# A change to a kernel

A Trainium2 kernel in raw Bass. Each change is traced through the code before it is run; then its result is given, and at the end why.

## The inputs

The reference program's inputs, by name, type and shape:

~~~text
x: float32 [8192, 64]
adj: float32 [8192, 8192]
L0_gnn_W: float32 [2, 128, 64]
L1_gnn_weight: float32 [64, 64]
L1_gnn_bias: float32 [64]
L2_gnn_u: float32 [8192, 64]
L3_gnn_W: float32 [64, 128]
~~~

## The kernel

This version passes the check below. Parts that the changes do not touch are left out, as marked.

~~~python
import concourse.bass as bass
from concourse import mybir
from contextlib import ExitStack
N = 8192
F = 64
P = 128
BLOCK = 512
NB = N // BLOCK
TPB = BLOCK // P
SQUARE = 32
QUARTERS = P // SQUARE
SQUARES = BLOCK // SQUARE
HALF = BLOCK // 2
NT = N // P
SWEEPS = 5
GROUP = 4
# ... lines 17 to 24 stand in the diff
FILLS = {2: (1, 1, 3, 1, 1, 1), 4: (3, 1, 2, 1, 0, 0)}
FILL_DOWN = (1, 3, 4, 5, 6, 2, 7, 8, 9)
REUSED_WITHIN = 12
RETAINED = ((NB - 1, NB - 4), (NB - 1, NB - 3), (NB - 1, NB - 2), (NB - 1, NB - 1), (NB - 2, NB - 2))
FILL_LAST = tuple((NB - 1, j) for j in range(NB - 5, NB))
# ... lines 30 to 47 stand in the diff
FIRST_CONSTS = 2
LATER_CONSTS = 6
CONSTS_AT = 3
class Row:
    def __init__(self, r):
        self.r = r
        self.sweep = r // NB + 1
        at = r % NB
# ... lines 56 to 59 left out
        self.single = {1: [*range(i + 1, NB), i], 3: [] if i else [i], 5: [*range(i, -1, -1)]}.get(self.sweep, [])
        self.double = {1: [*range(max(0, i - 2), i)], 2: [*range(NB - 1, i, -1)], 3: [*range(i)], 4: [*range(NB - 1, i, -1)]}\
            .get(self.sweep, [])
        self.sevens = []
        if self.sweep in SEVEN_SWEEPS and len(self.double) > SEVENS_OVER:
            first, end = PLAIN_FIRST, len(self.double) - PLAIN_END.get((self.sweep, i), 1)
            between = first + SEVENS_BEFORE_PLAIN
            self.sevens = [j for n, j in enumerate(self.double) if first <= n < end and n != between]
ROWS = [Row(r) for r in range(SWEEPS * NB)]
ROW_OF = {(row.sweep, row.i): row for row in ROWS}
class Block:
    def __init__(self, number, row, j, kind, first, last):
        self.number, self.row, self.j, self.kind, self.first, self.last = number, row, j, kind, first, last
        self.seven = kind == "double" and j in row.sevens
def make_plan():
    plan, count = [], [0]
    def extend(steps):
        for step in steps:
            if callable(step):
                step()
            else:
                plan.append(step)
    def blocks(row, js, kind, at=None):
        for n, j in enumerate(js):
            extend((at or {}).get(n, []))
            whole = {"single": row.single, "double": row.double}.get(kind, js)
            plan.append(("block", Block(count[0], row, j, kind, j == whole[0], j == whole[-1])))
            count[0] += 1
        extend((at or {}).get(len(js), []))
    def late(sweep, i, js, taken=True):
        blocks(ROW_OF[sweep, i], js, "late")
        taking = ("added", plan[-1][1])
        if taken:
            plan.append(taking)
        return taking
# ... lines 95 to 97 left out
    def row_of(row, post_at, hoisted=False, between=None):
        n_single = 0 if hoisted else len(row.single)
        total = n_single + len(row.double)
        before = [("post", ROWS[row.r - 1])] if row.r % NB or row.sweep == SWEEPS else []
        if row.double:
            post_at = min(post_at, total - 1)
        at = {n: [] for n in range(total + 1)}
        if n_single == 0:
            at[0].append(("first", row))
        if row.own:
            at[min(1, n_single)].append(("turn", row))
        at[min(post_at, total)] += before
        for n in range(1, total + 1):
# ... lines 111 to 118 stand in the diff
            at[total].append(("doubles", row))
            if n_single:
                blocks(row, row.single, "single", {n: at[n] for n in range(n_single)})
            blocks(row, row.double, "double", {n - n_single: at[n] for n in range(n_single, total + 1)})
        else:
            blocks(row, row.single, "single", at)
    def upwards(sweep, between=None):
        bottom, before = ROW_OF[sweep, NB - 1], ROW_OF[sweep - 1, NB - 1]
        fill = [*FILL_UP[sweep]]
        fills = FILLS[sweep]
        def fill_with(n, taken=True):
            takings = []
            for _ in range(n):
                i = fill.pop()
                takings.append(late(sweep, i, [i], taken))
            return takings
        taking = late(sweep, NB - 2, [NB - 2], False)
# ... lines 136 to 138 left out
        plan.extend(takings[:2])
        late(sweep, NB - 1, [NB - 1])
# ... lines 141 to 143 left out
        plan.extend(takings[2:])
        takings = fill_with(fills[1], False)
        if bottom.own:
            plan.extend(takings)
        plan.append(("post", bottom))
        if not bottom.own:
            plan.extend(takings)
        fill_with(fills[2])
        for i in range(NB - 2, -1, -1):
            row = ROW_OF[sweep, i]
            if i >= NB - 4:
                plan.append(("first", row))
                turning = [("turn", row)] if row.own else []
                if i == NB - 2:
                    plan.extend(turning)
                if i < NB - 2 and fills[NB - i]:
                    takings = fill_with(fills[NB - i], False)
                    plan.append(("post", ROWS[row.r - 1]))
                    plan.extend(takings)
                    plan.extend(turning)
                    if i == NB - 3:
                        fill_with(fills[NB - i + 1])
                    blocks(row, row.double, "double")
                else:
                    blocks(row, row.double, "double", {1: [("post", ROWS[row.r - 1])] if i < NB - 2 else []})
                plan.append(("doubles", row))
            else:
                row_of(row, 1, between=between)
    def downwards(row):
        if row.sweep == 3 and row.i >= 1 and row.i - 1 not in FILL_UP[4] and row.i - 1 not in TURN:
            late(4, row.i - 1, [row.i - 1])
    for row in ROWS[:NB]:
# ... lines 176 to 179 left out
        for n, j in enumerate(row.single):
            plan.append(("block", Block(count[0], row, j, "single", n == 0, n == len(row.single) - 1)))
            count[0] += 1
            if n == (at_first if row.r else NB // 2):
                if row.r:
                    plan.append(("post", ROWS[row.r - 1]))
# ... lines 186 to 190 left out
        if row.double:
            blocks(row, row.double, "double")
            plan.append(("doubles", row))
        downwards(row)
    upwards(2)
    first, second, third = ROWS[2 * NB: 2 * NB + 3]
    fill = [*FILL_DOWN]
    late(3, fill[0], [fill[0]])
    plan.append(("post", ROWS[2 * NB - 1]))
    takings = [late(3, i, [i], False) for i in fill[1:4]]
    plan.extend(takings[:2])
    blocks(first, first.single, "single")
    plan.append(("first", first))
    plan.extend(takings[2:])
    taking = late(3, fill[4], [fill[4]], False)
    plan.append(("post", first))
    plan.append(taking)
    for i in fill[5:8]:
        late(3, i, [i])
    blocks(second, second.double, "double")
    plan.append(("doubles", second))
    downwards(second)
    plan.append(("post", second))
    blocks(third, third.double[:1], "double")
    late(3, fill[8], [fill[8]])
    blocks(third, third.double[1:], "double")
    plan.append(("doubles", third))
    downwards(third)
    for row in ROWS[2 * NB + 3: 3 * NB]:
# ... lines 220 to 223 left out
    unturned = [*ROWS[4 * NB:]]
    def of_sweep_5(i, n):
        done = i + 1 if n >= READY_AT else i + 2
        def some():
            due[0] += 1 / SHARE
            ready = {k: [j for j in js if j >= done and (k, j) not in FILL_LAST] for k, js in open_blocks.items()}
            while due[0] >= TOGETHER and any(ready.values()):
                k = max(ready, key=lambda k: (min(len(ready[k]), TOGETHER), max([0, *ready[k]]), k))
                js = ready.pop(k)[:TOGETHER]
                due[0] -= len(js)
                open_blocks[k] = [j for j in open_blocks[k] if j not in js]
# ... lines 235 to 241 stand in the diff
    unposted = [ROWS[4 * NB - 1]]
    for row in ROWS[4 * NB:]:
        row.single = open_blocks[row.i]
        steps = []
        if row.i == NB - 1 or row.i == NB - 2 or row.i % 2:
            steps = [("post", of) for of in unposted]
            unposted = []
        unposted.append(row)
        if len(row.single) == 1:
            blocks(row, row.single, "single")
            plan.append(("first", row))
            plan.extend(steps)
        else:
            blocks(row, row.single, "single", {1: steps})
# ... lines 256 to 260 left out
        if row.i == 13:
            plan.extend(("scale", of) for of in unturned)
        if row.i == 9:
            plan.extend(("turn", of) for of in unturned)
        if row.i == 5:
            plan.extend(("turn_rest", of) for of in unturned)
    for row in unposted:
        plan.append(("post", row))
    return plan
# ... lines 270 to 276 stand in the diff
            steps.append(("close_below", of))
# ... lines 278 to 302 stand in the diff
BLOCKS = [block for what, block in PLAN if what == "block"]
ADDED = [last for what, last in PLAN if what in ("added", "added_both")]
def sums_in(b):
    i, j = b.row.i, b.j
    aside = j >= NB - ASIDE_ABOVE.get(i, 0) if j > i else i == j >= ASIDE_DIAGONAL
    if j > i:
        return "above" if b.kind == "double" and b.row.sweep == 4 and not aside \
            else "aside" if b.kind == "double" and b.row.sweep == 2 and aside else None
    if aside:
        return "aside" if b.kind == "late" and b.row.sweep == 3 else None
    return "below" if b.row.sweep == 1 and b.kind != "late" else None
PARTS = ("below", "above", "aside")
DEGREE_BLOCKS = [b for b in BLOCKS if sums_in(b)]
DEGREE_OF = {(part, i): [b for b in DEGREE_BLOCKS if b.row.i == i and sums_in(b) == part] for part in PARTS for i in range(NB)}
LATER_ROWS = [i for rows in FOLDED_LATER.values() for i in rows]
DEGREE_GROUPS = [*DEGREES_AT.values(), DEGREES_LAST]
def folded_at_once(part, i):
    return not (part == "below" and i in LATER_ROWS or part == "above" and i == 0)
def make_folds():
    folds = []
    for what, of in PLAN:
        if what == "block" and of in DEGREE_BLOCKS:
            part = sums_in(of)
            if of is DEGREE_OF[part, of.row.i][-1] and folded_at_once(part, of.row.i):
                folds.append((part, of.row.i))
        elif what == "close_below":
            folds.extend(("below", i) for i in FOLDED_LATER[of.i])
        elif what == "close_upper":
# ... lines 331 to 333 left out
def folded_with(rows):
    return max(n + 1 for n, (_, i) in enumerate(FOLDS) if rows[0] <= i < rows[1])
def degree_group(row):
    if row.sweep == SWEEPS:
        return len(DEGREE_GROUPS) - 1
    return [*DEGREES_AT].index(row.i)
class Load:
    def __init__(self, first):
        self.uses, self.slot, self.turn = [first], None, None
def make_loads():
    loads, of, latest = [], [], {}
    for b in BLOCKS:
        at = b.row.i, b.j
        load = latest.get(at)
# ... lines 348 to 355 left out
def place_loads(loads):
    opened = max(b.number for b in BLOCKS if b.seven)
    free = {slot: -1 if slot >= SHARED else opened for slot in range(SLOTS)}
    turns = {slot: 0 for slot in range(SLOTS)}
    for load in loads:
        first = load.uses[0].number
        slot = min((slot for slot in free if free[slot] < first), key=lambda slot: (free[slot], slot))
        load.slot, load.turn = slot, turns[slot]
        turns[slot] += 1
        free[slot] = load.uses[-1].number
LOADS, LOAD_OF = make_loads()
place_loads(LOADS)
SHIFTED = [row for row in ROWS if row.sweep in (2, 4)]
SEVEN_ROWS = [row for row in ROWS if row.sevens]
# ... lines 370 to 376 stand in the diff
    return sum(bool(row.single or not row.double) for row in ROWS[: r + 1])
def turned_by_tensor(row):
    return row.sweep == 2 and row.i == NB - 1
def closed_by_tensor(row):
    return row.sweep != 4 or row.i > NB - 4
def posts(r):
    return sum(closed_by_tensor(row) for row in ROWS[: r + 1])
def rows_turned_back(r):
    return sum(not closed_by_tensor(row) for row in ROWS[: r + 1])
def rows_with_own(r):
    return sum(turned_by_tensor(row) for row in ROWS[: r + 1])
def rows_in_squares(r):
    return sum(row.own and not turned_by_tensor(row) for row in ROWS[: r + 1])
def added_to(row):
    return max([n + 1 for n, last in enumerate(ADDED) if last.row is row], default=0)
# ... lines 392 to 394 left out
def make_places():
    singles = {bank: [] for bank in SINGLE}
    for n, (what, of) in enumerate(PLAN):
        if what == "block" and of.kind == "single" and of.first:
            singles[SINGLE[of.row.r % 2]].append((n, of.row.r))
        elif what == "block" and of.seven and of.j == of.row.sevens[0]:
            for bank in SINGLE:
                singles[bank].append((n, of.row.r))
    taken = {of.r: n for n, (what, of) in enumerate(PLAN) if what == "first" and not of.sevens or what == "mixed"}
    place_of, before, last, first = {}, {}, {}, None
    for n, (what, of) in enumerate(PLAN):
        choices = SPARE
        if what == "block" and of.kind in ("early", "late"):
# ... lines 408 to 411 left out
            use, key = ("added", of), PLAN[first][1].number
            if of.kind == "late":
                choices = SPARE + [bank for bank in SINGLE
                                   if all(taken[r] < first if at < first else at > n + IDLE_FOR for at, r in singles[bank])]
        elif what == "turn" and turned_by_tensor(of) or what == "degree":
            use, key = (what, of), (what, of.r)
        elif what == "block" and of.kind == "single" and of.first:
            use, key, choices = ("single", of.row), ("single", of.row.r), [SINGLE[of.row.r % 2]]
        elif what == "block" and of.seven and of.j == of.row.sevens[0]:
# ... lines 421 to 423 left out
        elif what == "mixed":
# ... lines 425 to 428 left out
        bank = min(choices, key=lambda bank: last.get(bank, (-1,))[0])
        place_of[key] = bank
        if use[0] == "added":
            place_of["taken", of.number] = bank
        before[key] = [last[bank][1]] if bank in last else []
# ... lines 434 to 436 left out
def make_begun():
    begun, fresh, held_over, count = set(), set(), {}, 0
    for what, of in PLAN:
        if what in ("added", "added_both"):
            for sweep in (1, 2) if what == "added_both" else (of.row.sweep,):
                if (sweep, of.row.i) not in begun:
                    fresh.add(("added", count, sweep))
                begun.add((sweep, of.row.i))
            count += 1
        elif what == "doubles":
            if (of.sweep + 1, of.i) not in begun:
                fresh.add(("doubles", of.r, of.sweep + 1))
            begun.add((of.sweep + 1, of.i))
        elif what == "first":
# ... lines 451 to 453 left out
def gnn_kernel(nc, adj, x, w_both, w_own, bias, u, identity, ones, out):
# ... lines 455 to 458 left out
    with ctx:
        def sb(name, shape):
            return ctx.enter_context(nc.sbuf_tensor(name, shape, f32))
        def bank(name):
            return ctx.enter_context(nc.psum_tensor(name, [P, BLOCK], f32))
        def sem(name):
            return ctx.enter_context(nc.semaphore(name))
# ... lines 466 to 470 left out
        store = sb("store", [P, SLOTS * SLOT])
        operand = sb("operand", [P, NT, 2 * F])
        partial = sb("partial", [P, NB, BLOCK])
        resid = sb("resid", [P, NT, F])
        w_stack = sb("w_stack", [P, SWEEPS, F])
        bias_sb = sb("bias_sb", [P, F])
        ident = sb("ident", [P, P])
        fold_sb = sb("fold_sb", [P, P])
        lane = sb("lane", [P, SQUARE])
        stack = sb("stack", [P, 2, BLOCK])
        scaled = sb("scaled", [P, 2, TPB, F])
        deg_part = sb("deg_part", [P, 2 * BLOCK])
        deg_quarter = sb("deg_quarter", [P, len(PARTS), NB, SQUARES])
        deg_plus = sb("deg_plus", [P, NB, TPB])
        rdeg = sb("rdeg", [P, NT])
        keep = sb("keep", [P, TPB, F])
        for_layer = sb("for_layer", [P, 2, TPB, F])
        tanh_out = for_layer
        u_in = for_layer
        centred = sb("centred", [P, GROUP, F])
        by_node = sb("by_node", [P, TPB, F])
        stats = sb("stats", [P, 2, GROUP, 6])
        moments = sb("moments", [P, 2, GROUP, 2])
# ... lines 494 to 500 stand in the diff
            return banks[name][n]
        mixing = scaled[:, :, :, :].rearrange("p s t f -> p (s t f)")
        def inside(at, *dims):
# ... lines 504 to 510 stand in the diff
        def operand_sums(sweep, j):
            at = SUMS * 3 * BLOCK + sums_place(sweep, j) * 4 * 2 * F
            return [store[:, at + n * 2 * F:at + (n + 1) * 2 * F].rearrange("p (t f) -> p t f", t=2) for n in range(4)]
        def below(i):
            return store[:, i * BLOCK:(i + 1) * BLOCK]
        loaded = [sem(f"loaded{i}") for i in range(SLOTS)]
        x_loaded = [sem(f"x_loaded{i}") for i in range(len(X_LOADS))]
# ... lines 518 to 521 left out
        eps_set = sem("eps_set")
# ... lines 523 to 539 left out
        sums_ready = sem("sums_ready")
        natural_taken = sem("natural_taken")
        deg_taken = sem("deg_taken")
        var_ready = sem("var_ready")
        first_ready = sem("first_ready")
        norm_ready = sem("norm_ready")
# ... lines 546 to 548 left out
        squares_ready = sem("squares_ready")
        tanh_ready = sem("tanh_ready")
        sd_ready = sem("sd_ready")
# ... lines 552 to 560 left out
        def data_of(b):
            at = LOAD_OF[b.number].slot * SLOT
            return store[:, at:at + SLOT]
        def wait_loaded(wait_ge, b):
            load = LOAD_OF[b.number]
            wait_ge(loaded[load.slot], 16 * (load.turn + 1))
        def wait_saved(wait_ge, r):
# ... lines 568 to 570 left out
            sevens = sum(row.r <= r for row in SEVEN_ROWS)
            if r >= NB and rows_with_doubles(r) > first + sevens:
                wait_ge(partial_saved, rows_with_doubles(r) - first - sevens)
            if sevens:
                wait_ge(sevens_added, sevens)
        def wait_partial(wait_ge, row):
# ... lines 577 to 579 left out
            if before.double:
                wait_saved(wait_ge, before.r)
        def wait_operand(wait_ge, sweep, j):
# ... lines 583 to 586 left out
            else:
                wait_ge(norm_ready, ROW_OF[sweep - 1, j].r + 1 - NB)
        def tiles(i):
            return slice(i * TPB, (i + 1) * TPB)
# ... lines 591 to 594 left out
        block = ctx.enter_context(nc.Block())
        @block.sync
        def _(sp):
            last_in = {}
            for n, load in enumerate(LOADS):
# ... lines 600 to 605 left out
                if old:
                    sp.wait_ge(blocks_used, old.uses[-1].number + 1)
                    for use in old.uses:
                        if use in DEGREE_BLOCKS:
                            sp.wait_ge(deg_added, DEGREE_BLOCKS.index(use) + 1)
                elif load.slot < SHARED:
                    sp.wait_ge(blocks_used, SEVEN_BLOCKS[-1].number + 1)
                last_in[load.slot] = load
                sp.dma_start(store[:, load.slot * SLOT:(load.slot + 1) * SLOT], adj[b.row.i, b.j])\
                    .then_inc(loaded[load.slot], 16)
        @block.gpsimd
        def _(pool):
            pool.memset(w_stack[:, 2:4, :], 0.0).then_inc(weights_cleared, 1)
            pool.memset(deg_quarter[:, :], 0.0).then_inc(deg_cleared, 1)
            for row in ROWS:
                if row.sweep == 3:
                    pool.wait_ge(norm_ready, row.r - 1 - NB)
                    pool.dma_start(u_in[:, row.r % 2], u[:, tiles(row.i), :]).then_inc(u_loaded[row.r % 2], 16)
        @block.tensor
        def _(pe):
            waited = {}
            def wait_new(semaphore, value):
                if waited.get(semaphore.name, 0) < value:
                    waited[semaphore.name] = value
                    pe.wait_ge(semaphore, value)
# ... lines 631 to 644 left out
            def wait_place(key):
                for what, of in USED_BEFORE[key]:
                    if what == "added":
                        wait_new(added_taken, ADDED.index(of) + 1)
# ... lines 649 to 652 left out
                    elif what == "seven":
                        wait_new(sevens_taken, SEVEN_ROWS.index(of) + 1)
# ... lines 655 to 664 left out
            def seven_products(b):
                wait_new(operand_combined, COMBINED.index((b.row.sweep, b.j)) + 1)
                if b.j == b.row.sevens[0]:
                    wait_place(("seven", b.row.r))
                wait_new(sums_made, SEVEN_BLOCKS.index(b) + 1)
                first_two, last_two = slice(b.j * TPB, b.j * TPB + 2), slice(b.j * TPB + 2, b.j * TPB + 4)
                mine, other = b.row.half, 1 - b.row.half
# ... lines 672 to 688 left out
            def double(b):
# ... lines 690 to 696 left out
            def early_or_late(b):
# ... lines 698 to 700 left out
                return (two_products if b.kind == "early" else one_product)(b, group_bank[0])
            def turn(row):
# ... lines 703 to 706 left out
                for k in range(2):
                    for h in range(2):
                        t = 2 * h + k
                        last = nc.tensor.matmul(acc[half_of(h), k * P:(k + 1) * P], operand[:, row.i * TPB + t, half_of(row.half)], ident[:, :], start=True, stop=True)
                last.then_inc(turned, 1)
            def post(row):
                if row.double:
                    wait_new(sums_ready, rows_with_doubles(row.r))
                else:
                    if row is ROWS[-1]:
# ... lines 717 to 725 left out
                elif row.own:
                    wait_new(squares_ready, rows_in_squares(row.r))
                if row.r >= 2:
                    before = ROWS[row.r - 2]
# ... lines 730 to 735 left out
                for t in range(TPB):
                    if row is ROWS[-1] and t == TPB // 2:
# ... lines 738 to 740 left out
                    for c in range(2):
                        nodes = slice(t * P + c * F, t * P + (c + 1) * F)
                        last = nc.tensor.matmul(acc[half_of(c), t * F:(t + 1) * F], stacked[:, nodes],
# ... lines 744 to 756 left out
            for what, of in PLAN:
                if what == "block":
                    wait_operand(wait_new, of.row.sweep, of.j)
                    if of.kind in ("double", "early"):
                        wait_operand(wait_new, of.row.sweep + 1, of.j)
                    wait_loaded(wait_new, of)
                    multiply = {"single": single, "double": double, "early": early_or_late, "late": early_or_late}
                    multiply[of.kind](of).then_inc(blocks_used, 1)
                elif what == "turn" and turned_by_tensor(of):
                    turn(of)
                elif what == "post" and closed_by_tensor(of):
                    post(of)
                elif what == "degree":
                    degrees(of)
# ... lines 771 to 780 stand in the diff
                if row.r >= (SWEEPS - 1) * NB + 2:
                    act.wait_ge(squares_ready, rows_in_squares(row.r - 2))
                for t in range(TPB):
                    last = nc.scalar.activation(scaled[:, row.r % 2, t], operand[:, row.i * TPB + t, half_of(row.half)],
                                                ACT.Copy, scale=deg_plus[:, row.i, t:t + 1])
                last.then_inc(own_scaled, 1)
            act.wait_ge(eps_set, 1)
            for g in range(2):
                deviation(GROUP, g % 2)
# ... lines 790 to 793 left out
            def load_constants():
# ... lines 795 to 798 left out
                for to, of in ((bias_sb, bias), (ident, identity)):
                    act.dma_start(to[:], of[:]).then_inc(later_consts, 16)
            for g in range(2, NGROUPS):
                deviation(GROUP, g % 2)
            for what, row in PLAN:
                if what in ("block", "added", "added_both", "combine", "sums7", "mixed", "close_upper", "close_below", "degree"):
                    continue
                slot = row.r % 2
                if what == "mix":
                    n = SEVEN_ROWS.index(row)
                    act.wait_ge(blocks_used, max(b.number for b in SEVEN_BLOCKS if b.row is row) + 1)
                    if n:
                        act.wait_ge(mix_done, n)
                    mine, other = half_of(row.half), half_of(1 - row.half)
                    nc.scalar.copy(mixing[mine, :], both[other, :]).then_inc(first_product_saved, 1)
                    nc.scalar.copy(partial[other, row.i, :], sums[other, :]).then_inc(other_saved, 1)
                elif what == "doubles" and row.sweep > 1 and not row.sevens:
                    act.wait_ge(blocks_used, used(row, "double", PLAN))
                    other = half_of(1 - row.half)
                    nc.scalar.copy(partial[other, row.i, :], double_acc[slot][other, :]).then_inc(partial_saved, 1)
                elif what == "scale" or what == "turn" and row.sweep == SWEEPS and row is not ROWS[-1]:
                    scale_own(row)
                elif what == "turn" and turned_by_tensor(row):
                    act.wait_ge(turned, rows_with_own(row.r))
                    got = bank_of(("turn", row.r))
                    for h in range(2):
                        last = nc.scalar.copy(stack[half_of(1 - row.half), slot, nodes_of(h)], got[half_of(h), 0:HALF])
                    last.then_inc(own_ready, 1)
                elif what == "post":
                    if row.r == CONSTS_AT:
                        load_constants()
                    if row.sweep <= 2:
                        act.wait_ge(posted, posts(row.r))
                        got = natural[slot][:, 0:TPB * F].rearrange("p (t f) -> p t f", t=TPB)
# ... lines 833 to 839 stand in the diff
                            at = row.i * TPB + t
                            last = nc.scalar.activation(operand[:, at, 0:F], resid[:, at, :], ACT.Relu,
                                                        bias=shift[:, t:t + 1], scale=rsd[:, t:t + 1])
                        last.then_inc(norm_ready, 1)
                    if row.sweep == SWEEPS:
                        if row is ROWS[-1]:
                            act.wait_ge(half_done, 1)
                            first = slice(row.i * TPB, row.i * TPB + TPB // 2)
                            act.dma_start(out[:, first, :], resid[:, first, :]).then_inc(out_stored[slot], 16)
                            act.wait_ge(natural_taken, row.r + 1 - 2 * NB)
                            rest = slice(row.i * TPB + TPB // 2, (row.i + 1) * TPB)
                            act.dma_start(out[:, rest, :], resid[:, rest, :]).then_inc(out_stored[slot], 16)
                            continue
                        act.wait_ge(natural_taken, row.r + 1 - 2 * NB)
                        act.dma_start(out[:, tiles(row.i), :], resid[:, tiles(row.i), :]).then_inc(out_stored[slot], 16)
            for slot in range(2):
                act.wait_ge(out_stored[slot], 16 * (NB // 2 + slot))
        @block.vector
        def _(dve):
            steps = [0]
            def link(instruction):
                steps[0] += 1
                instruction.then_inc(step, 1)
                dve.wait_ge(step, steps[0])
            norms = [0]
            def variances(values, n, slot):
                for t in range(n):
                    last = nc.vector.bn_stats(stats[:, slot, t, :], values[:, t, :])
                link(last)
                for t in range(n):
                    last = nc.vector.bn_aggr(moments[:, slot, t, :], stats[:, slot, t, :])
                last.then_inc(var_ready, 1)
            def normalize(values, n, slot):
                norms[0] += 1
                dve.wait_ge(sd_ready, norms[0])
                link(nc.vector.reciprocal(rsd[:, 0:n], sd[:, slot, 0:n]))
                for t in range(n):
                    last = nc.vector.tensor_scalar(centred[:, t, :], values[:, t, :], moments[:, slot, t, 0:1],
                                                   rsd[:, t:t + 1], ALU.subtract, ALU.mult)
                link(last)
            def shifts(row):
                norms[0] += 1
                dve.wait_ge(sd_ready, norms[0])
                if row is not SHIFTED[0]:
                    dve.wait_ge(norm_ready, row.r - NB)
                link(nc.vector.reciprocal(rsd[:, 0:TPB], sd[:, 0, 0:TPB]))
                nc.vector.scalar_tensor_tensor(shift[:, 0:TPB], moments[:, 0, 0:TPB, 0], -1.0, rsd[:, 0:TPB],
                                               ALU.mult, ALU.mult).then_inc(shift_ready, 1)
# ... lines 888 to 890 left out
            def first_operand(g):
# ... lines 892 to 894 left out
                normalize(resid[:, cut, :], GROUP, g % 2)
                nc.vector.tensor_scalar_max(operand[:, cut, 0:F], centred[:, :, :], 0.0).then_inc(first_ready, 1)
            def make_folding():
                dve.wait_ge(later_consts, 16 * LATER_CONSTS)
                link(nc.vector.reduce_sum(lane[:, :], ident[:, :].rearrange("p (q r) -> p r q", q=QUARTERS),
                                          axis=mybir.AxisListType.X))
                nc.vector.tensor_copy(fold_sb[:, :].rearrange("p (q r) -> p q r", q=QUARTERS),
                                      lane[:, :].unsqueeze(1).to_broadcast([P, QUARTERS, SQUARE])).then_inc(fold_made, 1)
            folds = [0]
            def fold(part, i, sums):
                folds[0] += 1
                nc.vector.transpose(deg_part[:, BLOCK:], sums).then_inc(deg_turned, 1)
# ... lines 907 to 909 left out
                nc.vector.reduce_sum(deg_quarter[:, PARTS.index(part), i, :], deg_part[:, BLOCK:].rearrange("p (b c) -> p b c", c=SQUARE),
                                     axis=mybir.AxisListType.X).then_inc(deg_squared, 1)
                dve.wait_ge(deg_squared, folds[0])
            def add_below(n, b):
                data, mine = data_of(b), DEGREE_OF["below", b.row.i]
                wait_loaded(dve.wait_ge, b)
                nc.vector.tensor_tensor(deg_part[:, :], data[:, 0:2 * BLOCK], data[:, 2 * BLOCK:], ALU.add).then_inc(deg_added, 1)
# ... lines 917 to 928 left out
            def add_along(part, n, b):
                acc, data, mine = deg_part[:, :], data_of(b), DEGREE_OF[part, b.row.i]
                wait_loaded(dve.wait_ge, b)
                if b is mine[0]:
                    nc.vector.tensor_tensor(acc, data[:, 0:2 * BLOCK], data[:, 2 * BLOCK:], ALU.add).then_inc(deg_added, 1)
                else:
                    link(nc.vector.tensor_tensor(acc, acc, data[:, 0:2 * BLOCK], ALU.add))
                    nc.vector.tensor_tensor(acc, acc, data[:, 2 * BLOCK:], ALU.add).then_inc(deg_added, 1)
# ... lines 937 to 946 left out
            def turn_in_squares(row, features=range(F // SQUARE)):
                if row.sweep == SWEEPS:
                    dve.wait_ge(own_scaled, row.r + 1 - (SWEEPS - 1) * NB)
                    before = ROW_OF[SWEEPS - 1, row.i]
                    dve.wait_ge(*((sums_ready, rows_with_doubles(before.r)) if before.double else (first_taken, rows_with_first(before.r))))
# ... lines 952 to 1005 left out
            def combine(row):
                sweep, j = row.sweep, row.i
                if sweep != SEVEN_SWEEPS[0]:
                    dve.wait_ge(blocks_used, max(b.number for b in SEVEN_BLOCKS if b.row.sweep < sweep) + 1)
# ... lines 1010 to 1012 left out
                mine, other = half_of(row.half), half_of(1 - row.half)
# ... lines 1014 to 1019 left out
                nc.vector.tensor_tensor(s4, x12, s2, ALU.subtract).then_inc(operand_combined, 1)
            def make_sums(b):
                n, at, out = SEVEN_BLOCKS.index(b), LOAD_OF[b.number].slot * SLOT, sums_at(b)
                if n >= SUMS:
                    dve.wait_ge(blocks_used, SEVEN_BLOCKS[n - SUMS].number + 1)
# ... lines 1025 to 1032 left out
                nc.vector.tensor_tensor(t4, y21, t2, ALU.subtract).then_inc(sums_made, 1)
            def mix(row):
                n = SEVEN_ROWS.index(row)
                mine = half_of(row.half)
# ... lines 1037 to 1040 left out
                dve.wait_ge(blocks_used, max(b.number for b in SEVEN_BLOCKS if b.row is row) + 1)
                stacked = stack[mine, row.r % 2, :]
                nc.vector.tensor_tensor(stacked, sums[mine, :], partial[mine, row.i, :], ALU.add)
                dve.wait_ge(first_product_saved, n + 1)
                link(nc.vector.tensor_tensor(mixing[mine, :], both[mine, :], mixing[mine, :], ALU.add))
                common = mixing[mine, nodes_of(0)]
                link(nc.vector.tensor_tensor(common, common, mixing[mine, nodes_of(1)], ALU.add))
                by_halves = stacked.rearrange("p (h i) -> p h i", h=2)
                nc.vector.tensor_tensor(by_halves, by_halves, common.unsqueeze(1).to_broadcast([F, 2, HALF]), ALU.add).then_inc(mix_done, 1)
            def mixed(row):
                n = SEVEN_ROWS.index(row)
                mine, other = half_of(row.half), half_of(1 - row.half)
# ... lines 1053 to 1056 left out
                link(nc.vector.tensor_tensor(by_halves, both[other, nodes_of(0)].unsqueeze(1).to_broadcast([F, 2, HALF]), by_halves, ALU.add))
                link(nc.vector.tensor_tensor(second, both[mine, nodes_of(0)], second, ALU.add))
                nc.vector.tensor_tensor(second, sums[mine, nodes_of(1)], second, ALU.add).then_inc(sevens_taken, 1)
            def take_doubles(row):
                part, other = half_of(row.half), half_of(1 - row.half)
                got = double_acc[row.r % 2]
                if row.single:
                    dve.wait_ge(blocks_used, used(row, "double", PLAN))
                    dve.wait_ge(first_taken, rows_with_first(row.r))
                    before = stack[part, row.r % 2, :]
                else:
# ... lines 1068 to 1071 left out
                    dve.wait_ge(blocks_used, used(row, "double", PLAN))
                    before = partial[part, row.i, :]
                    if row.sevens:
                        dve.wait_ge(mix_done, SEVEN_ROWS.index(row) + 1)
                        before = stack[part, row.r % 2, :]
                last = nc.vector.tensor_tensor(stack[part, row.r % 2, :], got[part, :], before, ALU.add)
                last.then_inc(sums_ready, 1)
                if row.sevens:
                    dve.wait_ge(sevens_taken, SEVEN_ROWS.index(row) + 1)
                    to = partial[other, row.i, :]
                    nc.vector.tensor_tensor(to, got[other, :], to, ALU.add).then_inc(sevens_added, 1)
                if row.sweep == 1:
                    add_to(partial[other, row.i, :], got[other, :], ("doubles", row.r, row.sweep + 1) in FRESH)\
                        .then_inc(partial_added, 1)
            def take_added(last, count):
# ... lines 1087 to 1092 left out
                for h in range(2):
                    adding = add_to(partial[half_of(row.half), row.i, nodes_of(h)], got[half_of(h), 0:HALF],
                                    ("added", count, row.sweep) in FRESH)
                adding.then_inc(added_taken, 1)
            def take_both(last, count):
# ... lines 1098 to 1101 left out
                add_to(partial[:, last.row.i, :], got[:, :], ("added", count, 1) in FRESH).then_inc(added_taken, 1)
            def take_degrees(row):
                n = degree_group(row)
                first, end = DEGREE_GROUPS[n]
                dve.wait_ge(deg_summed, n + 1)
                got = bank_of(("degree", row.r))[:, 0:(end - first) * SQUARES]\
                    .rearrange("p (i t q) -> p i t q", i=end - first, q=QUARTERS)
                for q in range(QUARTERS):
                    part = slice(q * SQUARE, (q + 1) * SQUARE)
                    last = nc.vector.tensor_scalar_add(deg_plus[part, first:end], got[part, :, :, q], 1.0)
# ... lines 1112 to 1117 stand in the diff
                value = resid[:, tiles(row.i), :]
                if row.sweep == 2:
                    dve.wait_ge(tanh_ready, row.r + 1)
                    link(nc.vector.tensor_tensor(value, value, tanh_out[:, slot], ALU.add))
# ... lines 1122 to 1129 stand in the diff
                    turn_back(row)
                    got = by_node[:, :, :]
                if row.sweep in (3, 4):
                    if closed_by_tensor(row):
                        dve.wait_ge(posted, posts(row.r))
                    nc.vector.tensor_tensor(value, got, value, ALU.add).then_inc(natural_taken, 1)
                    dve.wait_ge(natural_taken, row.r + 1 - 2 * NB)
                if row.sweep in (2, 4):
                    variances(value, TPB, 0)
# ... lines 1139 to 1146 stand in the diff
                        dve.wait_ge(half_posted, 1)
                    else:
                        dve.wait_ge(posted, posts(row.r))
                    for t in range(TPB):
                        if row is ROWS[-1] and t == TPB // 2:
                            last.then_inc(half_done, 1)
                            dve.wait_ge(posted, posts(row.r))
                            got = double_acc[0][:, 0:TPB * F].rearrange("p (t f) -> p t f", t=TPB)
                        at = row.i * TPB + t
# ... lines 1156 to 1162 stand in the diff
            count = 0
            for what, of in PLAN:
                if what == "block":
                    part = sums_in(of)
                    if part == "below":
                        add_below(DEGREE_BLOCKS.index(of), of)
                    elif part:
                        add_along(part, DEGREE_BLOCKS.index(of), of)
                elif what == "turn" and not turned_by_tensor(of):
                    turn_in_squares(of, range(F // SQUARE - 1) if of is ROWS[-1] else range(F // SQUARE))
                elif what == "turn_rest":
                    turn_in_squares(of, range(F // SQUARE - 1, F // SQUARE))
                elif what == "first":
# ... lines 1176 to 1178 left out
                elif what == "combine":
                    combine(of)
                elif what == "sums7":
                    make_sums(of)
                elif what == "mix":
                    mix(of)
                elif what == "mixed":
                    mixed(of)
                elif what == "doubles":
                    take_doubles(of)
                elif what == "added":
                    take_added(of, count)
                    count += 1
                elif what == "added_both":
                    take_both(of, count)
                    count += 1
                elif what == "post" and of.sweep > 1:
                    finish(of)
                elif what == "close_upper":
                    close("above", 0)
                elif what == "close_below":
                    close_below(of)
                elif what == "degree":
                    take_degrees(of)
def kernel(x, adj, L0_gnn_W, L1_gnn_weight, L1_gnn_bias, L2_gnn_u, L3_gnn_W):
# ... lines 1204 to 1206 left out
    def by_partition(a):
        return np.ascontiguousarray(np.asarray(a).reshape(NT, P, F).transpose(1, 0, 2))
    w0, w1 = np.asarray(L0_gnn_W)
    w3 = np.asarray(L3_gnn_W).T
    eye = np.eye(F, dtype=np.float32)
    both = [w0[:F], w1[:F], np.asarray(L1_gnn_weight), eye, w3[F:]]
    arrays = {
        "adj": np.ascontiguousarray(
            np.asarray(adj).reshape(NB, BLOCK, NB, TPB, P).transpose(0, 2, 4, 3, 1)
        ).reshape(NB, NB, P, TPB * BLOCK),
        "x": by_partition(x),
        "w_both": np.ascontiguousarray(np.stack([np.concatenate([w, w]) for w in both], axis=1)),
        "w_own": np.ascontiguousarray(np.stack([np.concatenate([w0[F:], w1[F:]]), np.concatenate([w3[:F], w3[:F]])], axis=1)),
        "bias": np.ascontiguousarray(np.broadcast_to(np.asarray(L1_gnn_bias), (P, F))),
# ... lines 1221 to 1225 left out
    aps = {name: nc.dram_tensor("in_" + name, a.shape, mybir.dt.float32, kind="ExternalInput").ap()
           for name, a in arrays.items()}
    aps["out"] = nc.dram_tensor("out_rows", (P, NT, F), mybir.dt.float32, kind="ExternalOutput").ap()
    gnn_kernel(nc, **aps)
    got = run_bass_kernel_spmd(nc, [{"in_" + name: a for name, a in arrays.items()}], core_ids=[0])
    rows = got.results[0]["out_rows"]
    return np.ascontiguousarray(np.asarray(rows).transpose(1, 0, 2)).reshape(N, F)
~~~

## The check

Each version is built for the chip and then run in the instruction-level simulator with its race detector on. The run must end, and the outputs must be finite and agree with the reference within bounds. A version can fail by a data race, a semaphore race, a deadlock, NaN or inf, wrong values, a read of memory that it has not written, or a refusal by the build. The simulator fills memory that was never written with NaN and refuses most reads of bytes that still belong to an earlier tile. The race detector takes semaphore waits and drains, with what follows from them, as order. Queue order serves between TensorE's matmuls and transposes, except in the row-tile case below; on another engine it does not order a compute instruction's write after an earlier compute instruction's read, whatever the distance. It also counts as data races, when nothing orders them, two engines on one PSUM bank and 32-partition quadrant, reads included; two matmuls from different row tiles of one tiling mode into one bank and quadrant; and two Pool instructions in which different Q7 cores both read or both write the same 16 partitions, the cores being counted from each operand's start partition. A wait on an engine's compute instruction covers its earlier compute instructions. Most reads of SBUF or PSUM bytes last written under another tensor's name are refused, padding included.

## Change 1, to the kernel above

~~~diff
--- before.py
+++ after.py
@@ -17,8 +17,8 @@
 NGROUPS = NT // GROUP
 X_LOADS = ((0, 0, 4), (1, 4, 8), (3, 8, 16))
 SLOT = TPB * BLOCK
-SHARED = 4
-RING = 9
+SHARED = 5
+RING = 8
 SLOTS = SHARED + RING
 TURN = (14, 15)
 FILL_UP = {2: (6, 7, 8, 9, 10, 11, 12, 13), 4: (7, 8, 9, 10, 11, 12, 13)}
@@ -30,18 +30,20 @@
 DEGREES_AT = {11: (12, 16), 7: (8, 12), 3: (4, 8), 0: (1, 4)}
 DEGREES_LAST = (0, 1)
 DEGREE_AFTER = 5
-ASIDE_ABOVE = {11: 2, 10: 3, 9: 4, 8: 5}
-ASIDE_DIAGONAL = NB - 4
+TURNS_AT = {4: (7,), 3: (7, 11), 2: (7, 11), 1: (7, 11), 0: (7, 10, 13, 16)}
+ASIDE_ABOVE = {11: 2, 10: 3}
+ASIDE_DIAGONAL = NB - 3
+DIAGONAL_IN = {3: NB - 1, 4: NB - 2, 5: NB - 3}
 FOLDED_LATER = {14: (14, 15), 13: (11, 12, 13)}
 SHARE = 1.0
 TOGETHER = 2
 READY_AT = 4
 SEVEN_SWEEPS = (2, 3)
-SEVENS_OVER = 7
-PLAIN_FIRST = 2
+SEVENS_OVER = 5
+PLAIN_FIRST = 1
 SEVENS_BEFORE_PLAIN = 2
 PLAIN_END = {(2, 0): 2, (3, NB - 1): 2}
-SUMS = 2
+SUMS = 3
 EPS = 1e-5
 P_DROP = 0.1
 WITH_OWN_OPERAND = (1, 2, 5)
@@ -111,8 +113,10 @@
             at[n] += between(row.i, n) if between else []
         if row.sweep == 4 and row.i in DEGREES_AT:
             at[min(DEGREE_AFTER, total)].append(("degree", row))
-        if row.sweep == 2 and row.i not in FILL_UP[2] or row.sweep == 3 and row.i and row.i not in FILL_DOWN:
-            at[1].append(lambda: late(row.sweep, row.i, [row.i]))
+        if row.sweep == 2 and row.i not in FILL_UP[2] or row.sweep == 3 and row.i not in (0, *FILL_DOWN, *DIAGONAL_IN.values()):
+            at[PLAIN_FIRST + SEVENS_BEFORE_PLAIN if row.sevens else 1].append(lambda: late(row.sweep, row.i, [row.i]))
+        if row.sweep == 3 and row.i in DIAGONAL_IN:
+            at[1].append(lambda: late(3, DIAGONAL_IN[row.i], [DIAGONAL_IN[row.i]]))
         if n_single:
             at[n_single].insert(0, ("first", row))
         if row.double:
@@ -235,7 +239,7 @@
                 late(SWEEPS, k, js)
         def own():
             known = [low for at, (low, _) in DEGREES_AT.items() if at > i or at == i and n > DEGREE_AFTER]
-            if known and n in (3, 5, 7, 9, 11) and unturned and unturned[0].i >= max(done, min(known)):
+            if known and n in TURNS_AT[min(i, 4)] and unturned and unturned[0].i >= max(done, min(known)):
                 plan.append(("turn", unturned.pop(0)))
         return [some, own]
     upwards(4, of_sweep_5)
@@ -270,7 +274,13 @@
 def with_sevens(plan):
     every = [b for what, b in plan if what == "block" and b.seven]
     columns = {(b.row.sweep, b.j) for b in every}
-    steps = []
+    of_row = {row.r: [b for b in every if b.row is row] for row in ROWS if row.sevens}
+    steps, made = [], set()
+    def sums7(following):
+        for b in following:
+            if b not in made:
+                made.add(b)
+                steps.append(("sums7", b))
     for what, of in plan:
         steps.append((what, of))
         if what == "post" and of.sweep == 2 and of.i in FOLDED_LATER:
@@ -278,25 +288,16 @@
         if what == "post" and (of.sweep, of.i) in columns:
             steps.append(("combine", of))
         elif what == "block" and of.seven:
-            n = every.index(of)
-            of_row = [b for b in every if b.row is of.row]
-            if of is of_row[-1]:
+            n, mine = every.index(of), of_row[of.row.r]
+            if of is mine[-1]:
                 steps.extend([("mix", of.row), ("mixed", of.row)])
-            following = every[n + SUMS:n + SUMS + 1]
-            if of is not of_row[-1] and following and following[0].row is of.row:
-                steps.append(("sums7", following[0]))
-    return with_first_sums(steps, every)
-def with_first_sums(steps, every):
-    rows = [row for row in ROWS if row.sevens]
-    firsts = {row.r: [b for b in every if b.row is row][:SUMS] for row in rows}
-    out = []
-    for what, of in steps:
-        out.append((what, of))
-        if what == "doubles" and of.r in firsts and of.r + 1 in firsts:
-            out.extend(("sums7", b) for b in firsts[of.r + 1])
-        elif what == "block" and of.kind == "double" and of.first and of.row in rows and of.row.r - 1 not in firsts:
-            out.extend(("sums7", b) for b in firsts[of.row.r])
-    return out
+            else:
+                sums7(b for b in every[n + SUMS:n + SUMS + 1] if b.row is of.row)
+                if of is mine[-2]:
+                    sums7(of_row.get(of.row.r + 1, [])[:1])
+        elif what == "doubles":
+            sums7(of_row.get(of.r + 1, [])[:SUMS])
+    return steps
 def used(row, kind, plan):
     return next(b.number for what, b in plan if what == "block" and b.row is row and b.kind == kind and b.last) + 1
 PLAN = with_sevens(make_plan())
@@ -370,7 +371,7 @@
 SEVEN_BLOCKS = [b for b in BLOCKS if b.seven]
 COMBINED = [(row.sweep, row.i) for what, row in PLAN if what == "combine"]
 def sums_place(sweep, j):
-    return sorted({j for s, j in COMBINED if s == sweep}, reverse=True).index(j)
+    return sorted({j for s, j in COMBINED if s == sweep}, reverse=sweep == SEVEN_SWEEPS[0]).index(j)
 def rows_with_doubles(r):
     return sum(bool(row.double) for row in ROWS[: r + 1])
 def rows_with_first(r):
@@ -494,7 +495,7 @@
         sd = sb("sd", [P, 2, GROUP])
         rsd = sb("rsd", [P, GROUP])
         shift = sb("shift", [P, GROUP])
-        eps = sb("eps", [P, 1]); extra_ = sb("extra_", [P, 512])
+        eps = sb("eps", [P, 2])
         banks = {"spare": spare, "single_acc": single_acc}
         def bank_of(key):
             name, n = PLACE_OF[key]
@@ -504,7 +505,8 @@
             base = store[:, at:at + 1]
             return bass.AP(base.tensor, base.offset, [base.ap[0], *([step, count] for step, count in dims), [1, HALF]])
         def sums_at(b):
-            return SEVEN_BLOCKS.index(b) % SUMS * 3 * BLOCK
+            n = SEVEN_BLOCKS.index(b) % SUMS
+            return n * 3 * BLOCK
         def block_sums(b):
             at = sums_at(b)
             return inside(at, (BLOCK, 2)), inside(at + HALF, (BLOCK, 2)), inside(at + 2 * BLOCK, (HALF, 2))
@@ -771,10 +773,11 @@
         @block.scalar
         def _(act):
             deviations = [0]
-            def deviation(n, slot):
+            def deviation(n, slot, kept=1.0):
                 deviations[0] += 1
                 act.wait_ge(var_ready, deviations[0])
-                nc.scalar.activation(sd[:, slot, 0:n], moments[:, slot, 0:n, 1], ACT.Sqrt, bias=eps[:, 0:1]).then_inc(sd_ready, 1)
+                added = eps[:, 0:1] if kept == 1.0 else eps[:, 1:2]
+                nc.scalar.activation(sd[:, slot, 0:n], moments[:, slot, 0:n, 1], ACT.Sqrt, bias=added, scale=kept * kept).then_inc(sd_ready, 1)
             def scale_own(row):
                 wait_operand(act.wait_ge, row.sweep, row.i)
                 act.wait_ge(deg_taken, 1 + next(n for n, (first, end) in enumerate(DEGREE_GROUPS) if first <= row.i < end))
@@ -833,7 +836,7 @@
                         to = operand[:, tiles(row.i), F:2 * F] if row.sweep == 1 else tanh_out[:, slot]
                         nc.scalar.activation(to, got, ACT.Tanh).then_inc(tanh_ready, 1)
                     if row.sweep in (2, 3, 4):
-                        deviation(TPB, 0)
+                        deviation(TPB, 0, 1.0 - P_DROP if row.sweep == 3 else 1.0)
                     if row.sweep in (2, 4):
                         act.wait_ge(shift_ready, SHIFTED.index(row) + 1)
                         for t in range(TPB):
@@ -1112,6 +1115,8 @@
                 last.then_inc(deg_taken, 1)
                 dve.wait_ge(deg_taken, n + 1)
                 link(nc.vector.reciprocal(rdeg[:, first * TPB:end * TPB], deg_plus[:, first:end, :].rearrange("p i t -> p (i t)")))
+            def of_tiles(per_node):
+                return per_node.unsqueeze(2).to_broadcast([P, TPB, F])
             def finish(row):
                 slot, k = row.r % 2, row.r % NB
                 got = natural[slot][:, 0:TPB * F].rearrange("p (t f) -> p t f", t=TPB)
@@ -1122,8 +1127,6 @@
                 if row.sweep == 3:
                     dve.wait_ge(u_loaded[slot], 16 * (k // 2 + 1))
                     dve.wait_ge(later_consts, 16 * LATER_CONSTS)
-                    nc.vector.tensor_scalar(keep[:, :, :], u_in[:, slot], P_DROP, 1.0 / (1.0 - P_DROP),
-                                            ALU.is_ge, ALU.mult)
                     with_bias = bias_sb[:, :].unsqueeze(1).to_broadcast([P, TPB, F])
                     link(nc.vector.tensor_tensor(value, value, with_bias, ALU.add))
                 if not closed_by_tensor(row):
@@ -1139,8 +1142,16 @@
                     shifts(row)
                 if row.sweep == 3:
                     variances(value, TPB, 0)
-                    normalize(value, TPB, 0)
-                    nc.vector.scalar_tensor_tensor(operand[:, tiles(row.i), F:2 * F], centred[:, 0:TPB, :], 0.0,
+                    dve.wait_ge(var_ready, norms[0] + 1)
+                    nc.vector.tensor_tensor(centred[:, :, :], value, of_tiles(moments[:, 0, 0:TPB, 0]), ALU.subtract)
+                    norms[0] += 1
+                    dve.wait_ge(sd_ready, norms[0])
+                    if row.i == 0:
+                        dve.wait_ge(norm_ready, row.r - NB)
+                    link(nc.vector.reciprocal(rsd[:, 0:TPB], sd[:, 0, 0:TPB]))
+                    link(nc.vector.scalar_tensor_tensor(keep[:, :, :], u_in[:, slot], P_DROP, of_tiles(rsd[:, 0:TPB]),
+                                                        ALU.is_ge, ALU.mult))
+                    nc.vector.scalar_tensor_tensor(operand[:, tiles(row.i), F:2 * F], centred[:, :, :], 0.0,
                                                    keep[:, :, :], ALU.max, ALU.mult).then_inc(norm_ready, 1)
                 if row.sweep == SWEEPS:
                     if row is ROWS[-1]:
@@ -1156,7 +1167,8 @@
                         last = nc.vector.scalar_tensor_tensor(value[:, t, :], got[:, t, :], rdeg[:, at:at + 1],
                                                               value[:, t, :], ALU.mult, ALU.add)
                     last.then_inc(natural_taken, 1)
-            nc.vector.memset(eps[:, :], EPS).then_inc(eps_set, 1)
+            nc.vector.memset(eps[:, 0:1], EPS)
+            nc.vector.memset(eps[:, 1:2], EPS * (1.0 - P_DROP) ** 2).then_inc(eps_set, 1)
             first_variances(0)
             for g in range(NGROUPS):
                 first_operand(g)
~~~

### Trace

1. Hunks in order.
- `SHARED` 4→5, `RING` 9→8: slots of `store`, `SLOTS` stays 13.
- `TURNS_AT` replaces `n in (3, 5, 7, 9, 11)`. `ASIDE_ABOVE`, `ASIDE_DIAGONAL`, `DIAGONAL_IN`: degree parts and late diagonals. `SEVENS_OVER`, `PLAIN_FIRST`, `SUMS`=3.
- `row_of`: late blocks go at index 3 in seven rows, and diagonals 15, 14, 13 go into sweep 3 rows 3, 4, 5.
- `own`: uses `TURNS_AT`.
- `with_sevens`: new placing of `sums7`.
- `sums_place`: ascending in sweep 3.
- `eps` becomes `[P, 2]`, `extra_` goes.
- `sums_at`: same formula.
- `deviation`: `kept`, scale and second eps column. Sweep 3 passes 0.9.
- `of_tiles`, and `finish` for sweep 3: `keep`, `centred`, `rsd`.
- Two memsets, with `eps_set` on the second.

2. Space in `store`. Sums take 3 * 3 * 512 = 4608 elements. The shared part is 5 * 2048 = 10240, leaving 5632, or 11 places of 512. Sweep 2 row 0: n = 1..12 without 3, so j = 14, 13, 11..3, 11 columns. Row 1 reaches j = 3 too. Sweep 3 rows 14 and 15: j = 1, 2, 4..12, 11 columns. The last place ends at exactly 10240. It fits. SBUF shrinks by 510 elements per partition.

3. Does combining overwrite unread `below` sums? (2,14) writes 4608..5119, which is `below(9)`. (2,13) writes `below(10)`. Rows 14, 15 and then 11, 12, 13 are closed by `close_below`, appended ahead of `combine` after posts 14 and 13. Column 12 is not combined, and (2,11) writes `below(11)` only after post 13. Closed by that plan order, since rows 9 and 10 fold in sweep 1.

4. `sums7` order. The first seven row is (2,9), with blocks at n = 1, 2, 4, indices 0, 1, 2. Row 10's `doubles` makes all three. After index 0, `every[3:4]` belongs to the next row and is filtered out. After index 1 (`mine[-2]`), index 3 is made and waits for block index 0. At row 9's `doubles`, indices 4 and 5 follow, needing 1 and 2 used. A long row makes n+3 after n. Indices thus rise by one and `sums_made` agrees with `SEVEN_BLOCKS.index(b) + 1`.

5. Can an early `make_sums` hold up DVE for ever? The next row's first seven is four blocks beyond the penultimate one: seven, plain, plain, seven. In an eight-slot ring its slot's former tenant is normally already used. The retention rules of `make_loads` are left out, so no exact slot table can be formed, but nothing printed closes a cycle.

6. Late at index 3. In row (2,9), sevens are n = 1, 2, 4, so the late product is added before `mix`. `singles` holds the row's first seven as `at < first`, with `taken[r]` at `mixed`, later than `first`, so the late group keeps off both `SINGLE` banks. Waits inside `mix` at 1037 to 1040 are left out.

7. Diagonals. (3,15), (3,14) and (3,13) run in rows 3, 4, 5 and need sweep 2 results, long posted. Each is a one-block `aside` part, so `deg_part` holds no open sum across them. Row 12's diagonal is now `below` in sweep 1. No fault.

8. Normalisation. Sqrt of 0.81*var + 0.81*EPS is 0.9*sd, so `rsd` carries 1/0.9. `keep` is (u >= 0.1) * rsd, the product with max(centred, 0) is right. `wait_ge(var_ready, norms[0] + 1)` precedes the read of `moments`. `link` orders `rsd` and `keep`, and its wait covers the earlier `centred` write. A wait on the second memset covers the first. Operands are fp32 SBUF, legal shapes.

9. `TURNS_AT`: are all rows but the last still turned within sweep 4? `unturned` runs from sweep 5 row 15 down, as the test `unturned[0].i >= max(done, min(known))` needs. Before: rows 10 and 9 turn 15, 14, 13, 12; row 7 turns 11; row 6 turns 10, 9, 8; row 3 turns 7, 6, 5; row 2 turns 4; row 0 turns 3, 2, 1. Only row 0 is left over, since the lowest `known` is 1.

10. After: `total` for sweep 4 row i is 15 - i, and `between` is called for `n in range(1, total + 1)`.
- Rows 11 to 9 never reach n = 7.
- Row 8, n=7: low 12, done 9, turns 15.
- Row 7: 14. Row 6: 13. Row 5: 12. Row 4: 11.
- Row 3, n = 7, 11: 10, 9. Row 2: 8, 7. Row 1: 6, 5.
- Row 0, n = 7, 10, 13: 4, 3, 2. The fourth entry, 16, needs `total` >= 16, but row 0 has 15 doubles and no singles.
Fourteen turns happen. `unturned` enters sweep 5 as rows 1 and 0.

11. What happens to row 1? At `row.i == 13` the plan appends `("scale", of)` for both, at 9 `("turn", of)` for both, at 5 `("turn_rest", of)` for both. ACT's branch is `what == "scale" or what == "turn" and row.sweep == SWEEPS and row is not ROWS[-1]`. Row 0 is `ROWS[-1]` and is scaled once. Row 1 is scaled at its `scale` and again at its `turn`.

12. Row 1 has r = 64 + 14 = 78, slot 0 of `scaled`. The first scaling brings `own_scaled` to 15, row 0's to 16, row 1's second to 17. DVE at `turn` runs `dve.wait_ge(own_scaled, row.r + 1 - (SWEEPS - 1) * NB)`, value 15, already met by the first scaling. It then works from `scaled[:, 0]`. ACT's second scaling waits for `squares_ready` at `rows_in_squares(76)`, that is row 3's turn, long past, and writes `scaled[:, 0]`. Its other waits are for the operand and degrees, also past. Neither engine waits for the other's step, so write and read are unordered.

13. Does anything else order them? DVE's later `turn_rest` of row 1 reads the slot as well, again with a wait for only 15. It also adds a second turn of the last 32 features, so `squares_ready` may run off its row count. The turn body after the wait is left out, as are lines 256 to 260 of the plan. Printed lines alone neither take row 1 off `unturned` nor order the second scaling.

14. Weighing. Storage, sums order and the dropout arithmetic hold. The fault is the dead entry 16: row 1 of sweep 5 falls into a leftover path built for `ROWS[-1]` alone, and ACT rewrites `scaled[:, 0]` beside DVE's reads. This is met on every schedule, ahead of any miscounted `squares_ready`. The forecast is a data race, the reserve being the unseen plan lines.

Verdict before the run: it fails with a data race (chance of passing: 23 in 100).

### Result

The version failed with a data race.

~~~text
RaceCondition: Single-core race (core 0)
WRITE(scaled) without proper synchronization with prior op READ(scaled) which is DVE instruction #3243, but this WRITE is only synchronized with DVE instructions through #3242.
Prior Instruction I-18742 : DVE StreamTranspose wait:S[sums_ready]>=59 out=[dt.float32@partial_set+524800:[[8192, 32], [128, 4], [1, 32]]] in=[dt.float32@scaled_set:[[512, 32], [64, 4], [1, 32]]] 
Current Instruction I-11947 : ACT Activation wait:S[squares_ready]>=44 out=[dt.float32@scaled_set:[[512, 128], [1, 64]]] in=[dt.float32@operand_set+512:[[8192, 128], [1, 64]], 0, dt.float32@deg_plus_set+4:[[64, 128], [1, 1]], 0] func=ActivationFunctionType.Copy 
~~~

## Trying a fix

Steps 10 to 12 found it. `operand_set+512` and `deg_plus_set+4` name row 1, and `squares_ready` 44 is `rows_in_squares(76)`: the ACT write is row 1's second scaling. DVE #3243, after `sums_ready` 59, reads slot 0 in its turn. Row 0's fourth entry must be at most 15.

~~~diff
--- before.py
+++ after.py
@@ -31,5 +31,5 @@
 DEGREES_LAST = (0, 1)
 DEGREE_AFTER = 5
-TURNS_AT = {4: (7,), 3: (7, 11), 2: (7, 11), 1: (7, 11), 0: (7, 10, 13, 16)}
+TURNS_AT = {4: (7,), 3: (7, 11), 2: (7, 11), 1: (7, 11), 0: (7, 10, 13, 15)}
 ASIDE_ABOVE = {11: 2, 10: 3}
 ASIDE_DIAGONAL = NB - 3
~~~

At `n` = 15 `own` is called, `done` is 1 and the lowest `known` is 1, so row 1 is turned once and only `ROWS[-1]` reaches the leftover path. Its scaling waits for row 3's squares, turned at 10; its operand and degrees come from steps at 1 and 5. `own_scaled` and `squares_ready` then follow their row counts. The turn now stands just before row 0's `doubles`. The left-out turn body and a later hidden fault are the remaining risks. Chance of passing: 85 in 100.

The patched version passed the check.

The pass confirms the fix. With 15 in place of 16, fifteen turns fall in sweep 4 and only `ROWS[-1]` is left over, so row 1 is scaled once; this cures the fault and adds no wait. All that it gives up is one step of the last spacing, 13 to 15. The table shows no other entry out of reach. The patched version was not run on a chip.

## Why change 1 failed

The deciding rule is the message's: ACT's write must be ordered after DVE's read, and no wait in `scale_own` counts row 1's own squares. Before the change, the odd steps up to 11 all lay within row 0's 15, so row 1 never reached the leftover path. On a chip the engines are unordered too, but the second scaling likely writes the same values; harm is unclear and not run.

The trace in hindsight. The forecast was right, and steps 10 to 12 decided it.
Step 2, "shrinks by 510 elements": 1+512 becomes 2, so 511.
Step 5, "four blocks beyond the penultimate one": row (2,9) has five, as its plain n = 3 lies between its last two sevens.
Step 6, "In row (2,9) ... the late product": `FILL_UP[2]` holds 9, so that row has none at index 3.
Steps 5, 6 and 13 leaned on left-out lines. Step 13's second turning of the last 32 features follows from the plan, its effect on `squares_ready` is unseen; the patched version lacks that second turning. Its pass also settles the doubts over load slots and `mix`, in the simulator only.

To carry over. When a table of steps replaces a periodic condition, count the entries that the loop can reach and that its guard accepts, and check that what is left over matches the single case the later code excludes.
